# A change to a kernel

A Trainium2 kernel in raw Bass. Each change is traced through the code before it is run; then its result is given, and at the end why.

## The inputs

From the reference program:

~~~python
kernel_name = 'mk_decoder_postln_d2_seqx_r4_e1c7a7'
~~~

The reference program's inputs, by name, type and shape:

~~~text
x: float32 [8, 256, 256]
ctx_1024: float32 [8, 120, 256]
mask_BxSxS2_ik0: int32 [8, 256, 120]
L0_attn_W_Q: float32 [16, 64, 256]
L0_attn_W_K: float32 [16, 64, 256]
L0_attn_W_V: float32 [16, 64, 256]
L0_attn_W_O: float32 [16, 256, 64]
L0_xattn_W: float32 [256, 256]
L0_xattn_b: float32 [256]
L0_ffn_gate_w: float32 [256, 8]
L0_ffn_dense_1_w: float32 [8, 1024, 256]
L0_ffn_dense_1_b: float32 [8, 1024]
L0_ffn_dense_2_w: float32 [8, 256, 512]
L0_ffn_dense_2_b: float32 [8, 256]
L1_attn_Wq: float32 [256, 256]
L1_attn_Wk: float32 [256, 256]
L1_attn_Wv: float32 [256, 256]
L1_attn_gate_w: float32 [256, 256]
L1_attn_gate_b: float32 [256]
L1_attn_p_w: float32 [256, 256]
L1_attn_p_b: float32 [256]
L1_attn_out_w: float32 [256, 256]
L1_attn_out_b: float32 [256]
L1_attn_clock_w: float32 [256, 16]
L1_attn_clock_b: float32 [16]
L1_attn_ln1_g: float32 [256]
L1_attn_ln1_b: float32 [256]
L1_attn_ln2_g: float32 [256]
L1_attn_ln2_b: float32 [256]
L1_attn_mlp_w1: float32 [256, 1024]
L1_attn_mlp_b1: float32 [1024]
L1_attn_mlp_w2: float32 [1024, 256]
L1_attn_mlp_b2: float32 [256]
L1_xattn_Wq: float32 [256, 256]
L1_xattn_Wk: float32 [256, 256]
L1_xattn_Wv: float32 [256, 256]
L1_xattn_Wp: float32 [256, 256]
L1_xattn_bp: float32 [256]
L1_ffn_W_r: float32 [256, 256]
L1_ffn_W_k: float32 [256, 256]
L1_ffn_W_v: float32 [256, 256]
L1_ffn_mu_r: float32 [256]
L1_ffn_mu_k: float32 [256]
~~~

## The kernel

This version passes the check below. Parts that the changes do not touch are left out, as marked.

~~~python
import concourse.bass as bass
from concourse import mybir
from contextlib import ExitStack
import numpy as np
F32 = mybir.dt.float32
I32 = mybir.dt.int32
U32 = mybir.dt.uint32
ALU = mybir.AluOpType
ACT = mybir.ActivationFunctionType
AX = mybir.AxisListType
B, S, D = 8, 256, 256
S2 = 120
P = 128
KD = D // P
GB = 2
G = B // GB
GT = GB * S
NT = GT // P
TILES = B * S // P
# ... lines 20 to 23 left out
NE, FF = 8, 512
# ... lines 25 to 27 left out
SLOT_TILES = 2 * B * S // P + NE - 1
# ... lines 29 to 34 left out
class Memory:
# ... lines 36 to 44 left out
    def sem(self, name):
        s = self.free.pop() if self.free else self.ctx.enter_context(self.nc.semaphore(name))
        self.used.append(s)
        return s
# ... lines 49 to 60 left out
class Norm:
    def __init__(self, mem, name, y=None, product=True, turned=True):
        self.stats = mem.sem(f"{name}_stats")
        self.rstd = mem.sem(f"{name}_rstd")
        self.normed = mem.sem(f"{name}_normed")
        if product:
            self.product = mem.sem(f"{name}_product")
            self.added = mem.sem(f"{name}_added")
        if turned:
            self.turned = mem.sem(f"{name}_turned")
            self.copied = mem.sem(f"{name}_copied")
# ... lines 72 to 98 left out
        if t >= 2:
            pe.wait_ge(n.copied, NT * g + t - 1)
        for k in range(KD):
            last = pe.transpose(banks[t % 2][:, k * P:(k + 1) * P], rows(t)[:, k * P:(k + 1) * P], ident)
        last.then_inc(n.turned, 1)
def norm_copy(act, g, n, banks, out):
    for t in range(NT):
        act.wait_ge(n.turned, NT * g + t + 1)
        act.activation(out(t), banks[t % 2][:, 0:D].rearrange("p (k n) -> p k n", k=KD),
                       ACT.Copy).then_inc(n.copied, 1)
def load_expert(sp, dram, keep, e):
    w1, w2, b1, b2 = keep["experts"]
    done = keep["expload"][e % EARLY]
    sp.dma_start(w1[:, e * W1:(e + 1) * W1].rearrange("p (k n) -> p k n", k=KD),
                 dram["w1"].rearrange("e (k p) n -> e p k n", p=P)[e]).then_inc(done, 16)
    sp.dma_start(w2[:, e * W2:(e + 1) * W2].rearrange("p (k n) -> p k n", k=FC),
                 dram["w2"].rearrange("e (k p) n -> e p k n", p=P)[e]).then_inc(done, 16)
    sp.dma_start(b2[:, e * D:(e + 1) * D], dram["b2"][e:e + 1, :].to_broadcast([P, D])).then_inc(done, 16)
def attention_layers(nc, dram, memory, keep):
    with ExitStack() as ctx:
        sb = memory.take
        bank = memory.bank
        sem = memory.sem
        w1, w2, b1, b2 = keep["experts"]
        ident = keep["ident"]
        wq, wk, wv = (sb([P, KD, E0]) for _ in range(3))
        wo = sb([P, PAIRS0, D])
        wx = sb([P, KD, D])
        bx = sb([P, KD])
        gate_w = sb([P, KD, NE])
        minus_half, eps = sb([P, NT]), sb([P, NT])
        mask0 = sb([P, CAUSAL])
        xg, xt = sb([P, NT, D]), sb([P, KD, GT])
        qt, kt = sb([P, PAIRS0, GT]), sb([P, PAIRS0, GT])
        v = sb([P, NT, E0])
        SLOTS0 = 4
        prob = sb([P, SLOTS0, 2, CAUSAL])
        mx, negmax, rowsum, inv = (sb([P, SLOTS0, 2, 2]) for _ in range(4))
        memory.mark = max(memory.mark, keep["behind"])
        OH = 2 * NT
        turning = sb([P, 2 * OH * P])
        probt = cut(turning, 0, (2, 2, CAUSAL))
        ohlow, ohhigh = cut(turning, 0, (OH, P)), cut(turning, OH * P, (OH, P))
        zt = sb([P, PAIRS0, GT])
        x1, x1t = sb([P, NT, D]), sb([P, KD, GT])
        mem, memt = sb([S2, GB, D]), sb([P, KD, GB, S2])
        maski, maskf = sb([P, NT, S2], I32), sb([P, NT, S2])
        qx = sb([P, KD, GT])
        probx, probxt = sb([P, NT, S2]), sb([S2, NT, P])
        mxx, negx, sumx, invx = (sb([P, NT]) for _ in range(4))
        x2t = sb([P, KD, GT])
        score8, top8 = sb([P, NT, NE]), sb([P, NT, 8])
        at8 = sb([P, NT, 8], U32)
        gd, ge, gq = (sb([P, NT]) for _ in range(3))
        lane, earlier, ones = sb([P, P]), sb([P, P]), sb([P, P])
        token, expert, number = sb([P, TILES]), sb([P, NT, NE]), sb([P, SLOT_TILES])
        both, running = sb([P, NT, NE]), sb([P, TILES + 1, NE])
        picked, high = sb([P, 2, NT, NE]), sb([P, 2, NT])
        code, low = sb([P, 2, TILES]), sb([P, 2, TILES])
        length, end, spare = sb([P, NE]), sb([P, NE]), sb([P, NE])
        passed = sb([P, SLOT_TILES, NE - 1])
        owner, column = sb([P, SLOT_TILES]), sb([P, SLOT_TILES])
        index, table = sb([P, 1]), sb([P, P])
        ROUND = 1.5 * 2 ** 23
        REGION = B * S // P
        qweights, kweights, vweights = (sem(f"a_{n}weights") for n in "qkv")
        weights, xloaded, loaded, const, rowsout = (sem(f"a_{n}") for n in ("weights", "xloaded", "loaded", "const", "rowsout"))
        chunk, ev_act, ev_dve = sem("chunk"), sem("ev_act"), sem("ev_dve")
        scores, shifted, exped, probs = sem("scores"), sem("shifted"), sem("exped"), sem("probs")
        tposed, tcopied, heads, zcopied = sem("tposed"), sem("tcopied"), sem("heads"), sem("zcopied")
        xmm, qxr, masked, inverted = sem("xmm"), sem("qxr"), sem("masked"), sem("inverted")
# ... lines 170 to 176 stand in the diff
        turned = memory.psum[:, 1024:2048].rearrange("p (b n) -> p b n", b=2)[:, :, 0:CAUSAL]
        QK = 2 * PAIRS0
        VC = NT * (E0 // 512)
        NCH = QK + VC
        HALF = NCH // 2
        LOADS = 3 + GB
        TURN1, QUERIES, LOGITS, TURNX, SUMS, TURN2, GATE = 3, 5, 7, 10, 12, 15, 17
        CHOOSE, COUNT, RANK = 19, 21, 23
        block = ctx.enter_context(nc.Block())
        def tok(t):
            return slice(t * P, (t + 1) * P)
        def x2(g, t):
            return keep["x"][:, NT * g + t, :]
        @block.sync
        def _(sp):
            def load_x(g):
                sp.dma_start(xt[:, :, :], dram["xt"].rearrange("(k p) n -> p k n", p=P)[:, :, bass.ts(g, GT)]).then_inc(xloaded, 16)
            def load_rest(g):
                sp.dma_start(xg[:, :, :], dram["x"].rearrange("(g t p) n -> g p t n", p=P, t=NT)[g]).then_inc(loaded, 16)
                sp.dma_start(maski[:, :, :], dram["mask"].rearrange("(g t p) n -> g p t n", p=P, t=NT)[g]).then_inc(loaded, 16)
                sp.dma_start(mem[:, :, :], dram["ctx"].rearrange("(g b) s n -> g s b n", b=GB)[g]).then_inc(loaded, 16)
                for b in range(GB):
                    sp.dma_start(memt[:, :, b, :], dram["ctxt"].rearrange("(g b) (k p) s -> g b p k s", b=GB, p=P)[g, b]).then_inc(loaded, 16)
            load_x(0)
            for dst, src, done in ((wq, dram["wq0"], qweights), (wk, dram["wk0"], kweights), (wv, dram["wv0"], vweights),
                                   (wo, dram["wo0"], weights), (wx, dram["wx0"], weights), (gate_w, dram["gate"], weights)):
                sp.dma_start(dst[:, :, :], src.rearrange("(k p) n -> p k n", p=P)).then_inc(done, 16)
            sp.dma_start(bx[:, :], dram["bx0"]).then_inc(weights, 16)
            load_rest(0)
            for g in range(G):
                if g + 1 < G:
                    sp.wait_ge(chunk, NCH * g + NCH)
                    load_x(g + 1)
                else:
                    sp.wait_ge(zcopied, UNITS * G)
                    sp.dma_start(b1[:, :, :], dram["b1"].rearrange("p (e c) -> p e c", e=NE)).then_inc(keep["b1load"], 16)
                    for e in range(EARLY):
                        load_expert(sp, dram, keep, e)
                for t in range(NT):
                    sp.wait_ge(n2.normed, NT * g + t + 1)
                    sp.dma_start(dram["x2"].rearrange("(i p) n -> i p n", p=P)[NT * g + t], x2(g, t)).then_inc(rowsout, 16)
                if g + 1 < G:
                    sp.wait_ge(n1.added, NT * g + NT)
                    sp.wait_ge(masked, g + 1)
                    sp.wait_ge(xlogit, NT * g + NT)
                    sp.wait_ge(n2.product, NT * g + NT)
                    load_rest(g + 1)
            sp.wait_ge(rowsout, 16 * NT * G)
        @block.gpsimd
        def _(pool):
            pool.memset(ident[:, :], 0.0)
            pool.memset(mask0[:, :], 0.0)
            pool.memset(minus_half[:, :], -0.5)
            pool.memset(eps[:, :], EPS)
            pool.drain()
            pool.affine_select(out=ident[:, :], in_=ident[:, :], compare_op=ALU.not_equal, fill=1.0, base=0,
                               pattern=[[-1, P]], channel_multiplier=1)
            for c in (0, S):
                pool.affine_select(out=mask0[:, c:c + P], in_=mask0[:, c:c + P], compare_op=ALU.is_ge,
                                   fill=-1e10, base=0, pattern=[[-1, P]], channel_multiplier=1)
            pool.drain()
            pool.nop().then_inc(const, 1)
            pool.memset(earlier[:, :], 1.0)
            pool.memset(ones[:, :], 1.0)
            for v, pattern, step in ((lane, [[1, P]], 0), (number, [[1, SLOT_TILES]], 0), (token, [[P, TILES]], 1), (index, [[1, 1]], 1)):
                pool.iota(v[:, :], pattern=pattern, base=0, channel_multiplier=step, allow_small_or_imprecise_dtypes=True)
            pool.iota(expert[:, :, :], pattern=[[0, NT], [1, NE]], base=0, channel_multiplier=0,
                      allow_small_or_imprecise_dtypes=True)
            pool.drain()
            pool.affine_select(out=earlier[:, :], in_=earlier[:, :], compare_op=ALU.is_ge, fill=0.0, base=-1,
                               pattern=[[1, P]], channel_multiplier=-1)
            pool.drain()
            pool.nop().then_inc(tables, 1)
            def one_hot(n, both_parts=True):
                r, t = n % 2, n // 2
                if n >= OH:
                    pool.wait_ge(placed, n - OH + 1)
                pool.tensor_scalar(ohlow[:, n % OH, :], lane[:, :], low[:, r, t:t + 1], None, ALU.is_equal).then_inc(hotlow, 1)
                if both_parts:
                    pool.tensor_scalar(ohhigh[:, n % OH, :], lane[:, :], code[:, r, t:t + 1], token[:, t:t + 1],
                                       ALU.is_equal, ALU.mult).then_inc(hothigh, 1)
            for g in range(G):
# ... lines 259 to 265 left out
                if g == G - 1:
                    pool.wait_ge(ranked, G - 1)
                    pool.wait_ge(heads, UNITS * G)
                    for n in range(OH):
                        one_hot(n)
                norm_rstd(pool, g, n1, eps[:, :], minus_half[:, :])
                if g == G - 1:
                    for n in range(OH, 2 * OH):
                        one_hot(n)
                norm_rstd(pool, g, n2, eps[:, :], minus_half[:, :])
            for n in range(2 * OH, 3 * OH):
                one_hot(n)
            pool.wait_ge(ranked, G)
            for n in range(3 * OH, 4 * OH):
                one_hot(n, both_parts=False)
        @block.tensor
        def _(pe):
# ... lines 283 to 310 left out
                if j >= 1:
                    pe.wait_ge(tcopied, UNITS * g + j)
                for n in range(2):
                    for k, c in enumerate((0, P, S)):
                        last = pe.transpose(bank[2 + n][:, k * P:(k + 1) * P],
                                            prob[:, j % SLOTS0, n, c:c + P], ident[:, :])
                last.then_inc(tposed, 1)
            def unit_heads(g, j):
                b, m = j // PAIRS0, j % PAIRS0
                pe.wait_ge(tcopied, UNITS * g + j + 1)
                if j >= 2:
                    pe.wait_ge(zcopied, UNITS * g + j - 1)
                for k, queries, probs_of in ((0, slice(0, S), slice(0, S)), (1, slice(P, S), slice(S, S + P))):
                    for n in range(2):
                        h = 2 * m + n
                        last = pe.matmul(bank[4 + j % 2][DH0 * n:DH0 * n + DH0, queries], v[:, 2 * b + k, h * DH0:(h + 1) * DH0],
                                         probt[:, j % 2, n, probs_of], start=k == 0, stop=k == 1)
                last.then_inc(heads, 1)
            def turn(g, n, rows, banks):
                for t in range(NT):
                    pe.wait_ge(n.normed, NT * g + t + 1)
                    if t >= 2:
                        pe.wait_ge(n.copied, NT * g + t - 1)
                    for k in range(KD):
                        last = pe.transpose(bank[banks[t % 2]][:, tok(k)], rows(t)[:, tok(k)], ident[:, :])
                    last.then_inc(n.turned, 1)
            def tail_queries(g):
                pe.wait_ge(n1.copied, NT * g + NT)
                for c in range(KD):
                    for k in range(KD):
                        last = pe.matmul(bank[4 + c][:, :], wx[:, k, tok(c)], x1t[:, k, :], start=k == 0, stop=k == KD - 1)
                    last.then_inc(xmm, 1)
            def tail_logits(g):
                pe.wait_ge(qxr, KD * g + KD)
                pe.wait_ge(loaded, 16 * LOADS * (g + 1))
                for t in range(NT):
                    if t >= 2:
                        pe.wait_ge(xshift, NT * g + t - 1)
                    for k in range(KD):
                        last = pe.matmul(bank[6 + t % 2][:, 0:S2], qx[:, k, tok(t)], memt[:, k, t // 2, :],
                                         start=k == 0, stop=k == KD - 1)
                    last.then_inc(xlogit, 1)
            def tail_turn(g):
                for t in range(NT):
                    pe.wait_ge(xexp, NT * g + t + 1)
                    if t >= 2:
                        pe.wait_ge(xtc, NT * g + t - 1)
                    pe.transpose(bank[2 + t % 2][0:S2, 0:P], probx[:, t, :], ident[:, :]).then_inc(xtp, 1)
            def tail_sums(g):
                for t in range(NT):
                    pe.wait_ge(xtc, NT * g + t + 1)
                    if t >= 2:
                        pe.wait_ge(n2.added, NT * g + t - 1)
                    pe.matmul(bank[4 + t % 2][:, 0:D], probxt[:, t, :], mem[:, t // 2, :],
                              start=True, stop=True).then_inc(n2.product, 1)
            def tail_gate(g):
                pe.wait_ge(xtc, NT * g + NT)
                for t in range(NT):
                    pe.wait_ge(n2.copied, NT * g + t + 1)
                    for k in range(KD):
                        last = pe.matmul(bank[2][:, t * NE:(t + 1) * NE], x2t[:, k, tok(t)], gate_w[:, k, :],
                                         start=k == 0, stop=k == KD - 1)
                last.then_inc(gmm, 1)
            def count(g):
                pe.wait_ge(chosen, g + 1)
                if g == 0:
                    pe.wait_ge(tables, 1)
                pe.wait_ge(xtc, NT * g + NT)
                pe.matmul(bank[3][:, 0:NT * NE], earlier[:, :], both[:, :, :].rearrange("p t e -> p (t e)"), start=True, stop=False)
                last = pe.matmul(bank[3][:, 0:NT * NE], ones[:, :], running[:, NT * g:NT * (g + 1), :].rearrange("p t e -> p (t e)"),
                                 start=False, stop=True)
# ... lines 382 to 391 stand in the diff
            for c in range(NCH):
                project(0, c)
            for g in range(G):
                pe.wait_ge(ev_act, HALF * (g + 1))
                pe.wait_ge(ev_dve, HALF * (g + 1))
                if g >= 1:
                    pe.wait_ge(n2.copied, NT * g)
                    pe.wait_ge(n2.added, NT * g)
                    pe.wait_ge(gread, g)
                    pe.wait_ge(ranked, g)
                for i in range(UNITS + 4):
                    if i < UNITS:
                        unit_scores(g, i)
                    if 3 <= i < UNITS + 3:
                        unit_turn(g, i - 3)
                    if i >= 4:
                        unit_heads(g, i - 4)
                pe.wait_ge(zcopied, UNITS * g + UNITS)
                if g == 0:
                    pe.wait_ge(weights, 4 * 16)
                for t in range(NT):
                    if t >= 2:
                        pe.wait_ge(n1.added, NT * g + t - 1)
                    for m in range(PAIRS0):
                        last = pe.matmul(bank[6 + t % 2][:, 0:D], zt[:, m, tok(t)], wo[:, m, :],
                                         start=m == 0, stop=m == PAIRS0 - 1)
                    last.then_inc(n1.product, 1)
                if g == G - 1:
                    place(0)
                for c in range(NCH + 1):
                    if c == TURN1:
                        turn(g, n1, lambda t: x1[:, t, :], (2, 3))
                    if c == QUERIES:
                        tail_queries(g)
                    if c == LOGITS:
                        pe.wait_ge(n1.added, NT * g + NT)
                        tail_logits(g)
                    if c == TURNX:
                        tail_turn(g)
                    if c == SUMS:
                        tail_sums(g)
                    if c == TURN2:
                        if g == G - 1:
                            place(OH)
                        pe.wait_ge(xshift, NT * g + NT)
                        turn(g, n2, lambda t: x2(g, t), (6, 7))
# ... lines 438 to 446 stand in the diff
            pe.wait_ge(gathered, 1)
            pe.wait_ge(selected, 1)
            pe.matmul(bank[1][:, 0:SLOT_TILES], table[:, :], passed[:, :, 0], start=True, stop=True).then_inc(sourced, 1)
        def target(c):
            if c < QK:
                return (qt if c < PAIRS0 else kt)[:, c % PAIRS0, :]
            c -= QK
            return v[:, c // 2, (c % 2) * 512:(c % 2 + 1) * 512]
        @block.scalar
        def _(act):
            def leave(g, c):
                act.wait_ge(chunk, NCH * g + c + 1)
                act.activation(target(c), bank[c % 2][:, :], ACT.Copy).then_inc(ev_act, 1)
            def rows_copy(g, n, banks, out):
                for t in range(NT):
                    act.wait_ge(n.turned, NT * g + t + 1)
                    act.activation(out[:, :, tok(t)], bank[banks[t % 2]][:, 0:D].rearrange("p (k n) -> p k n", k=KD),
                                   ACT.Copy).then_inc(n.copied, 1)
            for c in range(0, NCH, 2):
                leave(0, c)
            for g in range(G):
                for i in range(UNITS + 5):
                    if i < UNITS:
                        act.wait_ge(shifted, UNITS * g + i + 1)
                        for n in range(2):
                            for t in range(2):
                                c = slice(t * P, t * P + P * (t + 1))
                                last = act.activation(prob[:, i % SLOTS0, n, c], prob[:, i % SLOTS0, n, c], ACT.Exp,
                                                      bias=negmax[:, i % SLOTS0, n, t:t + 1], scale=DH0 ** -0.5,
                                                      accum_out=rowsum[:, i % SLOTS0, n, t:t + 1])
                        last.then_inc(exped, 1)
                    j = i - 5
                    if 0 <= j < UNITS:
                        b, m = j // PAIRS0, j % PAIRS0
                        act.wait_ge(heads, UNITS * g + j + 1)
                        act.activation(zt[:, m, b * S:(b + 1) * S], bank[4 + j % 2][:, 0:S], ACT.Copy).then_inc(zcopied, 1)
                if g == 0:
                    act.wait_ge(weights, 4 * 16)
                for c in range(NCH + 1):
                    if c == TURN1:
                        rows_copy(g, n1, (2, 3), x1t)
                    if c == QUERIES:
                        act.wait_ge(xmm, KD * g + 1)
                        act.activation(qx[:, 0, :], bank[4][:, :], ACT.Identity, bias=bx[:, 0:1]).then_inc(qxr, 1)
                    if c == LOGITS:
                        for t in range(NT):
                            act.wait_ge(xshift, NT * g + t + 1)
                            act.activation(probx[:, t, :], probx[:, t, :], ACT.Exp, bias=negx[:, t:t + 1],
                                           accum_out=sumx[:, t:t + 1]).then_inc(xexp, 1)
                    if c == TURNX:
                        for t in range(NT):
                            act.wait_ge(xtp, NT * g + t + 1)
                            act.activation(probxt[:, t, :], bank[2 + t % 2][0:S2, 0:P], ACT.Copy).then_inc(xtc, 1)
                    if c == TURN2:
                        rows_copy(g, n2, (6, 7), x2t)
                    if c == GATE:
                        act.wait_ge(gdiff, g + 1)
                        act.activation(ge[:, :], gd[:, :], ACT.Exp).then_inc(gexp, 1)
                    if c < NCH and c % 2 == 0 and g + 1 < G:
                        leave(g + 1, c)
        @block.vector
        def _(dve):
            def leave(g, c):
                dve.wait_ge(chunk, NCH * g + c + 1)
                dve.tensor_copy(target(c), bank[c % 2][:, :]).then_inc(ev_dve, 1)
            def choose(g):
                tiles = slice(NT * g, NT * (g + 1))
                if g == 0:
                    dve.wait_ge(tables, 1)
                    dve.memset(running[:, 0, :], 0.0)
                dve.drain()
                for r in range(2):
                    dve.tensor_tensor(keep["chosen"][:, r, tiles, :], expert[:, :, :],
                                      keep["at"][:, tiles, r:r + 1].to_broadcast([P, NT, NE]), ALU.is_equal)
# ... lines 521 to 526 left out
            def rank(g):
# ... lines 528 to 533 left out
                place, at = keep["rank"][:, :, tiles], keep["at"][:, tiles, :].rearrange("p t r -> p r t")
                dve.tensor_reduce(place, picked[:, :, :, :], AX.X, ALU.add)
                dve.drain()
                dve.tensor_scalar(high[:, :, :], place, -(P - 1) / 2, 1 / P, ALU.add, ALU.mult)
# ... lines 538 to 542 left out
                dve.scalar_tensor_tensor(low[:, :, tiles], high[:, :, :], -float(P), place, ALU.mult, ALU.add)
# ... lines 544 to 546 left out
            def columns():
# ... lines 548 to 557 left out
                dve.tensor_tensor(passed[:, :, :], number[:, :].unsqueeze(2).to_broadcast([P, SLOT_TILES, NE - 1]),
# ... lines 559 to 567 left out
                dve.tensor_tensor(column[:, :], column[:, :], number[:, :], ALU.add)
                dve.drain()
                dve.tensor_scalar(passed[:, :, 0], column[:, :], index[:, 0:1], None, ALU.is_equal).then_inc(selected, 1)
# ... lines 571 to 573 left out
            for g in range(G):
# ... lines 575 to 584 left out
                                dve.tensor_tensor_reduce(out=prob[:, i % SLOTS0, n, c], in0=bank[SCORES[i % 2][n]][:, c], in1=mask0[:, c],
                                                         scale=1.0, scalar=-3e38, op0=ALU.add, op1=ALU.max,
                                                         accum_out=mx[:, i % SLOTS0, n, t:t + 1])
                        dve.drain()
                        dve.tensor_scalar(negmax[:, i % SLOTS0, :, :], mx[:, i % SLOTS0, :, :], -DH0 ** -0.5, None,
                                          ALU.mult).then_inc(shifted, 1)
                    j = i - 1
                    if 0 <= j < UNITS:
                        dve.wait_ge(exped, UNITS * g + j + 1)
                        dve.reciprocal(inv[:, j % SLOTS0, :, :], rowsum[:, j % SLOTS0, :, :]).then_inc(inverted, 1)
                    j = i - 3
                    if 0 <= j < UNITS:
                        dve.wait_ge(tposed, UNITS * g + j + 1)
                        if j >= 2:
                            dve.wait_ge(heads, UNITS * g + j - 1)
                        dve.tensor_copy(probt[:, j % 2, :, :], turned).then_inc(tcopied, 1)
                for t in range(NT):
                    dve.wait_ge(n1.product, NT * g + t + 1)
                    dve.tensor_tensor(n1.y[:, t, :], bank[6 + t % 2][:, 0:D], xg[:, t, :], ALU.add).then_inc(n1.added, 1)
                    norm_tile_stats(dve, g, n1, t)
                for c in range(NCH + 1):
                    if c == TURN1 - 2:
                        norm_rows(dve, g, n1, lambda t: x1[:, t, :])
                    if c == QUERIES:
                        if g == 0:
                            dve.wait_ge(weights, 4 * 16)
                        dve.wait_ge(xmm, KD * g + KD)
                        dve.tensor_scalar(qx[:, 1, :], bank[5][:, :], bx[:, 1:2], None, ALU.add).then_inc(qxr, 1)
                    if c == LOGITS:
                        for t in range(NT):
                            dve.drain()
                            dve.wait_ge(xlogit, NT * g + t + 1)
                            dve.tensor_tensor_reduce(out=probx[:, t, :], in0=bank[6 + t % 2][:, 0:S2], in1=maskf[:, t, :],
                                                     scale=1.0, scalar=-3e38, op0=ALU.add, op1=ALU.max, accum_out=mxx[:, t:t + 1])
                            dve.drain()
                            dve.tensor_scalar(negx[:, t:t + 1], mxx[:, t:t + 1], -1.0, None, ALU.mult).then_inc(xshift, 1)
                    if c == SUMS:
                        dve.wait_ge(xexp, NT * g + NT)
                        dve.reciprocal(invx[:, :], sumx[:, :])
                        dve.drain()
                        for t in range(NT):
                            dve.wait_ge(n2.product, NT * g + t + 1)
                            dve.scalar_tensor_tensor(n2.y[:, t, :], bank[4 + t % 2][:, 0:D], invx[:, t:t + 1], x1[:, t, :],
                                                     ALU.mult, ALU.add).then_inc(n2.added, 1)
                            norm_tile_stats(dve, g, n2, t)
                        norm_rows(dve, g, n2, lambda t: x2(g, t))
                    if c == GATE:
                        dve.wait_ge(gmm, g + 1)
                        dve.tensor_copy(score8[:, :, :], bank[2][:, 0:NT * NE].rearrange("p (t e) -> p t e", t=NT)).then_inc(gread, 1)
                        dve.drain()
                        for t in range(NT):
                            dve.max(top8[:, t, :], score8[:, t, :])
                        dve.drain()
                        for t in range(NT):
                            dve.max_index(at8[:, t, :], top8[:, t, :], score8[:, t, :])
                        dve.tensor_tensor(gd[:, :], top8[:, :, 1], top8[:, :, 0], ALU.subtract).then_inc(gdiff, 1)
                        dve.drain()
                        dve.tensor_copy(keep["at"][:, NT * g:NT * (g + 1), :], at8[:, :, 0:2])
                    if c == CHOOSE:
                        choose(g)
                        first, second = (keep["weight"][:, NT * g:NT * (g + 1), r] for r in range(2))
                        dve.wait_ge(gexp, g + 1)
                        dve.tensor_scalar(gq[:, :], ge[:, :], 1.0, None, ALU.add)
                        dve.drain()
                        dve.reciprocal(first, gq[:, :])
                        dve.drain()
                        dve.tensor_tensor(second, first, ge[:, :], ALU.mult)
                    if c == RANK:
                        rank(g)
                    if c < NCH and c % 2 and g + 1 < G:
                        leave(g + 1, c)
            for n in range(3 * OH, 4 * OH):
# ... lines 657 to 663 stand in the diff
            dve.wait_ge(sourced, 1)
            dve.tensor_copy(keep["source"][:, :], bank[1][:, 0:SLOT_TILES])
def expert_layer(nc, dram, memory, keep):
    with ExitStack() as ctx:
        sb = memory.take
        bank = memory.bank
        sem = memory.sem
        alone = memory.alone
        w1, w2, b1, b2 = keep["experts"]
        bias = b1[:, :, :].rearrange("p e c -> p (e c)")
        ident, chosen, rank, base, owneri, source = (keep[n] for n in ("ident", "chosen", "rank", "base", "owner", "source"))
        first = sb([P, 2, TILES])
        ARRIVING = 20
        rows, rowst = sb([P, 2, D]), sb([P, 2, KD, P])
        gate, value, sig = (sb([P, FF]) for _ in range(3))
        hidden, wfix = sb([P, 2, FF]), sb([P, 2, W1])
        y = sb([P, 2, D])
        expload, b1load, ready = keep["expload"], keep["b1load"], sem("e_ready")
        rturned, rcopied = sem("rturned"), sem("rcopied")
        gathered, ystored = ([sem(f"{n}{s}") for s in range(2)] for n in ("gathered", "ystored"))
        upgate, upvalue, clipped, gated, mixed, hready = (sem(n) for n in ("upgate", "upvalue", "clipped", "gated", "mixed", "hready"))
        down, yread, wcopied = (sem(n) for n in ("down", "yread", "wcopied"))
        BANKG, BANKV, BANKY, BANKR = (0, 1), (2, 3), (4, 5), (6, 7)
        block = ctx.enter_context(nc.Block())
        @block.sync
        def _(sp):
# ... lines 690 to 695 stand in the diff
        def _(pool):
            def gather(j):
                pool.indirect_dma_start(rows[:, j % 2, :], None, dram["x2"][:, :],
                                        bass.IndirectOffsetOnAxis(ap=source[:, j:j + 1], axis=0)).then_inc(gathered[j % 2], 16)
            gather(0)
            gather(1)
# ... lines 702 to 712 stand in the diff
        def _(pe):
            def turn_rows(j):
                pe.wait_ge(gathered[j % 2], 16 * (j // 2) + 16)
                for k in range(KD):
                    last = pe.transpose(bank[BANKR[j % 2]][:, k * P:(k + 1) * P], rows[:, j % 2, k * P:(k + 1) * P], ident[:, :])
                last.then_inc(rturned, 1)
            def owner_of(j):
                return pe.value_load(owneri[0:1, j:j + 1], min_val=0, max_val=NE - 1)
            def up(j, half):
                if half == 0:
                    pe.wait_ge(rcopied, j + 1)
                    pe.wait_ge(wcopied, j + 1)
                for c in range(FC):
                    for k in range(KD):
                        last = pe.matmul(bank[(BANKG, BANKV)[half][j % 2]][:, c * P:(c + 1) * P],
                                         wfix[:, j % 2, k * 2 * FF + half * FF + c * P:k * 2 * FF + half * FF + (c + 1) * P], rowst[:, j % 2, k, :],
                                         start=k == 0, stop=k == KD - 1)
                last.then_inc((upgate, upvalue)[half], 1)
            def down_product(j, e):
                pe.wait_ge(hready, j + 1)
                if j >= 2:
                    pe.wait_ge(yread, j - 1)
                for k in range(FC):
                    last = pe.matmul(bank[BANKY[j % 2]][:, 0:D], hidden[:, j % 2, k * P:(k + 1) * P], w2[:, bass.ds(e * W2 + k * D, D)],
                                     start=k == 0, stop=k == FC - 1)
                last.then_inc(down, 1)
            turn_rows(0)
            up(0, 0)
            up(0, 1)
            turn_rows(1)
            e = owner_of(0)
            for j in range(SLOT_TILES):
                if j + 1 < SLOT_TILES:
                    up(j + 1, 0)
                    up(j + 1, 1)
                if j + 2 < SLOT_TILES:
                    turn_rows(j + 2)
                down_product(j, e)
                if j + 1 < SLOT_TILES:
                    e = owner_of(j + 1)
        @block.scalar
        def _(act):
            def copy_rows(j):
                act.wait_ge(rturned, j + 1)
                act.activation(rowst[:, j % 2, :, :], bank[BANKR[j % 2]][:, 0:D].rearrange("p (k n) -> p k n", k=KD), ACT.Copy).then_inc(rcopied, 1)
            def sigmoid(j):
                act.wait_ge(clipped, j + 1)
                act.activation(sig[:, :], gate[:, :], ACT.Sigmoid, scale=1.702).then_inc(gated, 1)
            def copy_weights(j):
                e = act.value_load(owneri[0:1, j:j + 1], min_val=0, max_val=NE - 1)
                if j < ARRIVING:
                    act.wait_ge(ready, e + 1)
                    act.sem_inc(alone, 1)
                elif j == ARRIVING:
                    act.wait_ge(ready, NE)
                if j >= 2:
                    act.wait_ge(upvalue, j - 1)
                act.activation(wfix[:, j % 2, :], w1[:, bass.ds(e * W1, W1)], ACT.Copy).then_inc(wcopied, 1)
            copy_weights(0)
            copy_rows(0)
            sigmoid(0)
            copy_weights(1)
            copy_rows(1)
            for j in range(SLOT_TILES):
                if j + 2 < SLOT_TILES:
                    copy_weights(j + 2)
                if j + 1 < SLOT_TILES:
                    sigmoid(j + 1)
                if j + 2 < SLOT_TILES:
                    copy_rows(j + 2)
                act.wait_ge(yread, j + 1)
                act.dma_start(dram["y2"].rearrange("(j p) n -> p j n", p=P)[:, j, :], y[:, j % 2, :]).then_inc(ystored[j % 2], 16)
        @block.vector
        def _(dve):
# ... lines 787 to 791 left out
            dve.tensor_reduce(first[:, :, :], chosen[:, :, :, :], AX.X, ALU.add)
            dve.drain()
            dve.scalar_tensor_tensor(rank[:, :, :], first[:, :, :], float(P), rank[:, :, :], ALU.mult, ALU.add)
# ... lines 795 to 798 left out
            def step(j, e):
# ... lines 800 to 802 left out
                for c in range(FC):
                    last = dve.tensor_scalar(gate[:, c * P:(c + 1) * P], bank[BANKG[s]][:, c * P:(c + 1) * P],
# ... lines 805 to 811 left out
                dve.wait_ge(mixed, j + 1)
                dve.scalar_tensor_tensor(hidden[:, s, :], value[:, :], -8.0, sig[:, :], ALU.max, ALU.mult).then_inc(hready, 1)
# ... lines 814 to 826 left out
def last_layers(nc, dram, memory, keep):
    with ExitStack() as ctx:
# ... lines 829 to 831 left out
        sem = memory.sem
# ... lines 833 to 879 left out
        early, weights, rows, loaded, const, stored = (sem(f"l_{n}") for n in ("early", "weights", "rows", "loaded", "const", "stored"))
        backed = [sem(f"backed{n}") for n in range(2 * NT)]
        fmm, fmread, qkmm, sqd, vmm, vcop = (sem(n) for n in ("fmm", "fmread", "qkmm", "sqd", "vmm", "vcop"))
        lgate, clr, gcr, ginv, uready, clogged, pmaxed, pexp, sumr, lsum, qsum, qfr, kfr = (sem(n) for n in (
            "lgate", "clr", "gcr", "ginv", "uready", "clogged", "pmaxed", "pexp", "sumr", "lsum", "qsum", "qfr", "kfr"))
        ssready, rnr, turning, swung, roped = (sem(n) for n in ("ssready", "rnr", "turning", "swung", "roped"))
        qktp, qkt, s1, s1m, s1e, av1, utc, ttp, ogr, ogtp, ogc = (sem(n) for n in (
            "qktp", "qkt", "s1", "s1m", "s1e", "av1", "utc", "ttp", "ogr", "ogtp", "ogc"))
        biased0, biased1, biased2, m1mm, m1g = (sem(n) for n in ("biased0", "biased1", "biased2", "m1mm", "m1g"))
        xq, xqr, xkm, xkr, xvm, xvr, xs, xshift, xe, xp, xtp, xtc, xav, xz = (sem("l_" + n) for n in (
            "xq", "xqr", "xkm", "xkr", "xvm", "xvr", "xs", "xshift", "xe", "xp", "xtp", "xtc", "xav", "xz"))
        apart, mixed, kmm, relu, kact, rmm, rsig = (sem("l_" + n) for n in ("apart", "mixed", "kmm", "relu", "kact", "rmm", "rsig"))
# ... lines 892 to 896 left out
        PERIODS = G + 2
# ... lines 898 to 906 left out
        def stages(p):
            front = p if p < G else None
            middle = p - 1 if 0 <= p - 1 < G else None
            rear = p - 2 if 0 <= p - 2 < G else None
            return front, middle, rear
        @block.sync
        def _(sp):
            def load(done, pairs):
                for dst, src in pairs:
                    sp.dma_start(dst[:, :, :], dram[src].rearrange("(k p) n -> p k n", p=P)).then_inc(done, 16)
            sp.dma_start(bm1[:, :], dram["bm1"]).then_inc(rows, 16)
            sp.dma_start(cols[:, :, :], dram["cols"]).then_inc(rows, 16)
            sp.dma_start(rope[:, :, :], dram["rope"]).then_inc(rows, 16)
            sp.dma_start(parity[:, :], dram["parity"]).then_inc(rows, 16)
            sp.dma_start(brow[:, :, :], dram["rows"].rearrange("(o r) n -> o r n", o=1).to_broadcast([P, 3, D])).then_inc(rows, 16)
            load(early, ((wgate, "wgate"), (wclock, "wclock"), (wpp, "wpp"), (wqk, "wqk"), (wv1, "wv1")))
            sp.wait_ge(n3.stats, 1)
            load(weights, ((wout, "wout"), (wm1, "wm1"), (wm2, "wm2"), (wxq, "wxq"), (wxk, "wxk"), (wxv, "wxv"), (wxp, "wxp"),
                           (wr, "wr"), (wk2, "wk2"), (wv2, "wv2")))
            def store(g):
                for t in range(NT):
                    sp.wait_ge(n8.normed, NT * g + t + 1)
                    sp.dma_start(dram["out"].rearrange("(i p) n -> i p n", p=P)[NT * g + t], x(g, t)).then_inc(stored, 16)
            for p in range(PERIODS):
# ... lines 931 to 933 left out
                if a is not None:
                    if a >= 1:
                        sp.wait_ge(xvm, GB * a)
                    for b in range(GB):
                        sp.dma_start(memt[:, :, b * S2:(b + 1) * S2], dram["ctxt"].rearrange("(g b) (k p) s -> g b p k s", b=GB, p=P)[a, b]).then_inc(loaded, 16)
            store(G - 1)
            sp.wait_ge(stored, 16 * NT * G)
        @block.gpsimd
        def _(pool):
# ... lines 943 to 987 left out
            for p in range(PERIODS):
# ... lines 989 to 1009 left out
                if a is not None and a + 1 < G:
                    pool.wait_ge(vmm, NT * a + NT)
                    gather(a + 1)
                if a is not None:
# ... lines 1014 to 1016 left out
                    if a + 1 < G:
# ... lines 1018 to 1025 left out
        def _(pe):
# ... lines 1027 to 1060 left out
            def scores(g, units):
                q = units[0] // 2
                b, m, odd = q // 4, q % 4 // 2, q % 2
                first = units[0] - 1 if len(units) == 1 else units[0]
                if first >= 1:
                    pe.wait_ge(s1e, PAIRS1 * g + first)
# ... lines 1067 to 1117 left out
            def down(g, first, last):
                for i in range(first, last):
# ... lines 1120 to 1146 left out
            for p in range(PERIODS):
# ... lines 1148 to 1247 left out
                if z is not None:
                    pe.wait_ge(mixed, 2 * z + 1)
                    for c in range(KD):
                        product(bank[6 + c][:, :], [(wk2[:, k, tok(c)], xk[:, k, :]) for k in range(KD)]).then_inc(kmm, 1)
                    pe.wait_ge(mixed, 2 * z + 2)
# ... lines 1253 to 1290 left out
                else:
# ... lines 1292 to 1307 left out
                    if a + 1 < G:
# ... lines 1309 to 1311 left out
        def _(act):
# ... lines 1313 to 1391 left out
            for p in range(PERIODS):
# ... lines 1393 to 1484 left out
                if z is not None:
                    act.wait_ge(mixed, 2 * z + 2)
# ... lines 1487 to 1509 left out
                if a is not None:
                    if a + 1 < G:
# ... lines 1512 to 1514 left out
                for b in range(2):
                    if a is not None and a + 1 < G:
# ... lines 1517 to 1520 left out
        def _(dve):
# ... lines 1522 to 1551 left out
            def mix(g, mu, dst):
# ... lines 1553 to 1558 left out
                last.then_inc(mixed, 1)
            def sums(dst, first, second, op0):
                for m in range(KD):
                    for b in range(GB):
                        part = slice(b * S, (b + 1) * S)
                        last = dve.tensor_tensor_scan(dst[:, m, part], ones[:, :] if first is None else first[:, m, part],
# ... lines 1565 to 1631 left out
            for p in range(PERIODS):
# ... lines 1633 to 1733 left out
                else:
                    for q in range(QUADS1):
# ... lines 1736 to 1746 left out
                        if a + 1 < G:
# ... lines 1748 to 1761 left out
            for b in range(2):
                normalise(G - 1, n8, lambda t: x(G - 1, t), b)
def decoder(nc, dram):
    with ExitStack() as ctx:
# ... lines 1766 to 1774 left out
        first = memory.mark
        keep["experts"] = (memory.take([P, NE * W1]), memory.take([P, NE * W2]), memory.take([P, NE, 2 * FC]), memory.take([P, NE * D]))
        keep["behind"] = memory.mark
        keep["expload"] = [memory.sem(f"expload{n}") for n in range(EARLY)]
        keep["b1load"] = memory.sem("b1load")
        memory.mark = first
# ... lines 1781 to 1788 left out
def laid_out(a):
# ... lines 1790 to 1802 left out
    return {
# ... lines 1804 to 1807 left out
        "wx0": t(a["L0_xattn_W"]), "bx0": columns(a["L0_xattn_b"]), "gate": a["L0_ffn_gate_w"],
# ... lines 1809 to 1839 left out
~~~

## The check

Each version is built for the chip and then run in the instruction-level simulator with its race detector on. The run must end, and the outputs must be finite and agree with the reference within bounds. A version can fail by a data race, a semaphore race, a deadlock, NaN or inf, wrong values, a read of memory that it has not written, or a refusal by the build. The simulator fills memory that was never written with NaN and refuses most reads of bytes that still belong to an earlier tile.

## Change 1, to the kernel above

~~~diff
--- before.py
+++ after.py
@@ -170,7 +170,8 @@
         xlogit, xshift, xexp, xtp, xtc = (sem(n) for n in ("xlogit", "xshift", "xexp", "xtp", "xtc"))
         gmm, gread, gdiff, gexp = sem("gmm"), sem("gread"), sem("gdiff"), sem("gexp")
         tables, chosen, counted, ranked = sem("tables"), sem("chosen"), sem("counted"), sem("ranked")
-        hotlow, hothigh, placed, gathered, selected, sourced = (sem(n) for n in ("hotlow", "hothigh", "placed", "tabled", "selected", "sourced"))
+        hotlow, hothigh, lasthigh, placed, gathered, selected, sourced = (sem(n) for n in (
+            "hotlow", "hothigh", "lasthigh", "placed", "tabled", "selected", "sourced"))
         n1, n2 = Norm(memory, "n1"), Norm(memory, "n2")
         UNITS = GB * PAIRS0
         SCORES = ((0, 1), (6, 7))
@@ -382,10 +383,13 @@
                 if g == G - 1:
                     last = pe.matmul(bank[3][:, NT * NE:NT * NE + NE], ones[:, :], running[:, TILES, :], start=True, stop=True)
                 last.then_inc(counted, 1)
-            def place(first):
-                for n in range(first, first + OH):
+            def place(first, number=OH):
+                for n in range(first, first + number):
                     pe.wait_ge(hotlow, n + 1)
-                    pe.wait_ge(hothigh, n + 1)
+                    if n < 3 * OH:
+                        pe.wait_ge(hothigh, n + 1)
+                    else:
+                        pe.wait_ge(lasthigh, n - 3 * OH + 1)
                     pe.matmul(bank[0][:, 0:P], ohhigh[:, n % OH, :], ohlow[:, n % OH, :],
                               start=n == 0, stop=n == 4 * OH - 1).then_inc(placed, 1)
             pe.wait_ge(const, 1)
@@ -438,9 +442,11 @@
                     if c == GATE:
                         tail_gate(g)
                         if g == G - 1:
-                            place(2 * OH)
+                            place(2 * OH, OH // 2)
                     if c == COUNT:
                         count(g)
+                        if g == G - 1:
+                            place(2 * OH + OH // 2, OH // 2)
                     if c < NCH and g + 1 < G:
                         project(g + 1, c)
             place(3 * OH)
@@ -657,7 +663,7 @@
                 r, t = n % 2, n // 2
                 dve.wait_ge(placed, n - OH + 1)
                 dve.tensor_scalar(ohhigh[:, n % OH, :], lane[:, :], code[:, r, t:t + 1], token[:, t:t + 1],
-                                  ALU.is_equal, ALU.mult).then_inc(hothigh, 1)
+                                  ALU.is_equal, ALU.mult).then_inc(lasthigh, 1)
             columns()
             dve.wait_ge(placed, 4 * OH)
             dve.tensor_copy(table[:, :], bank[0][:, 0:P]).then_inc(gathered, 1)
@@ -690,6 +696,9 @@
             for e in range(NE):
                 sp.wait_ge(expload[e % EARLY], 48 * (e // EARLY + 1))
                 sp.sem_inc(ready, 1)
+                if e == 0:
+                    sp.wait_ge(gathered[0], 16)
+                    sp.wait_ge(gathered[1], 16)
                 if e + EARLY < NE:
                     load_expert(sp, dram, keep, e + EARLY)
         @block.gpsimd
@@ -702,11 +711,11 @@
             for done in keep["cleared"]:
                 pool.sem_clear(done)
             for j in range(SLOT_TILES):
-                pool.wait_ge(gated, j + 1)
-                pool.tensor_tensor(sig[:, :], gate[:, :], sig[:, :], ALU.mult).then_inc(mixed, 1)
                 if j + 2 < SLOT_TILES:
                     pool.wait_ge(rturned, j + 1)
                     gather(j + 2)
+                pool.wait_ge(gated, j + 1)
+                pool.tensor_tensor(sig[:, :], gate[:, :], sig[:, :], ALU.mult).then_inc(mixed, 1)
             for s in range(2):
                 pool.wait_ge(ystored[s], 16 * ((SLOT_TILES + 1 - s) // 2))
         @block.tensor
~~~

### Trace

1. The diff, hunk by hunk.
 - a. Attention semaphores: `lasthigh` is added (tuple of seven names, seven strings).
 - b. `place(first, number=OH)`: for n < 3*OH it waits on `hothigh`, otherwise on `lasthigh` at n - 3*OH + 1. It writes bank 0 and reads `ohhigh` and `ohlow`, slot n % OH.
 - c. PE, last group: GATE places only OH // 2, and COUNT places the other half after `count(g)`.
 - d. DVE tail: the increment moves from `hothigh` to `lasthigh`.
 - e. Expert SP: after `ready` for e = 0, it waits for `gathered[0]` and `gathered[1]` at 16.
 - f. Expert Pool loop: `gather(j + 2)` with its wait on `rturned` moves ahead of the wait on `gated` and the multiply.

2. Constants. B = 8, S = 256, GB = 2 give G = 4, GT = 512, NT = 4, TILES = 16, so OH = 8 and there are 4*OH = 32 placements. SLOT_TILES = 32 + 7 = 39. `sem` takes a freed semaphore or a new one. The attention layer names 57 after the change, the expert layer 16. The last layer names roughly 75 plus its norms, and pops the free list first. Reuse keeps the number down: the free list exists for that purpose, and one more freed name is one more to pop. The lines that free and that fill `keep["cleared"]` are left out.

3. Counts of `hothigh` and `lasthigh`. Pool calls `one_hot(n)` with both parts for n = 0..7, 8..15 and 16..23, so `hothigh` ends at 24. The calls for 24..31 use `both_parts=False` and raise only `hotlow`, which ends at 32. DVE runs n = 24..31, raising `lasthigh` to 8. PE waits `hothigh` 1..24 for n = 0..23 and `lasthigh` 1 at n = 24, 8 at n = 31. Every wait has its increment, and each semaphore now has one incrementing engine. This closes.

4. Does the name `number` break anything? The parameter shadows the SBUF tile `number` only inside `place`, whose body never reads the tile. `columns` and Pool's iota use the outer one. No effect.

5. Coverage of placements on PE in g = 3: `place(0)` does 0..7, `place(OH)` 8..15, `place(2 * OH, OH // 2)` 16..19, `place(2 * OH + OH // 2, OH // 2)` 20..23, `place(3 * OH)` 24..31. Each n occurs once, in order. `start=n == 0` and `stop=n == 31` are unchanged.

6. Can `count(3)` between 19 and 20 disturb the accumulation in bank 0? It writes `bank[3]` only, and the Trainium skill's PSUM page limits a first matmul's clearing to the bank holding its output. `project(g + 1, c)`, which uses banks 0 and 1 by the drains in `leave`, does not run for g = 3. The sum in bank 0 survives.

7. Does the split deadlock? PE at n = 16 needs `hothigh` 17. Pool's `one_hot(16)` waits `placed` 9, reached in `place(OH)` at TURN2. For n = 20 Pool waits `placed` 13, for n = 23 `placed` 16, all before GATE. Pool reaches `pool.wait_ge(ranked, G)` only after 23, so it never holds back the second half. DVE reaches `choose(3)` after `gmm` and `gexp`, and `gmm` is raised in `tail_gate` before the placement. PE's `count(3)` then raises `counted`, `rank(3)` raises `ranked`, and Pool and DVE make 24..31. DVE waits `placed` 17 for n = 24, given at n = 16, and 24 for n = 31, given at n = 23. No cycle.

8. Are slots overwritten early? DVE at n = 24 writes `ohhigh` slot 0, last read by matmul 16, covered by `placed` 17. Pool's `ohlow` at 24 uses the same wait. At n = 20 Pool writes slot 4, covered by `placed` 13. Tiles n // 2 = 8..11 belong to groups 0..2, whose codes are ready by the wait `ranked` at G - 1. Moving 20..23 later changes no writer.

9. SP's new waits. `gather(0)` and `gather(1)` stand at the head of Pool's shown stream, with no wait on `ready` before them, so they raise `gathered[0]` and `gathered[1]` to 16. SP therefore resumes and issues the remaining loads. ACT's `act.wait_ge(ready, e + 1)` may wait longer, but neither first gather needs ACT. No hang.

10. Can SP's wait at 16 be met by a mixture of DMAs? The Trainium skill's DMA page warns that two DMAs in flight on one semaphore can fill each other's count. `gather(2)` also raises `gathered[0]`, but Pool first waits `rturned` 1, raised by `turn_rows(0)` after PE waited `gathered[0]` at 16. `gather(3)` follows `rturned` 2 likewise. So 16 comes only from the first gather. SP may look when the value is already 32; the threshold still holds and SP takes no data from it. The next increments are unordered with SP's waits but follow the one that each wait counts; how the detector treats that is not shown in code.

11. The moved gather and `rows`. `gather(j + 2)` writes slot j % 2. Its reader is `turn_rows(j)`, whose last transpose raises `rturned` to j + 1; transposes complete in order. Middle trip j = 10: Pool waits `rturned` 11, writes slot 0 with tile 12, and PE waits `gathered[0]` at 16*6 + 16 = 112, the seventh even gather. The guard stays with the gather.

12. Can waiting on `rturned` before multiplying deadlock? At j = 0 and 1, `turn_rows(0)` and `turn_rows(1)` need no `mixed`: `up(0)` needs `rcopied` 1 and `wcopied` 1, which precede `sigmoid(0)` and follow nothing from Pool but the gather. At general j, `turn_rows(j)` follows `up(j - 1, ...)` in PE's trip j - 2, after `down_product(j - 3)`. That needs `hready` j - 2, hence `mixed` j - 2, from Pool's trip j - 3. `up(j - 1)` needs `rcopied` j, behind `sigmoid(j - 2)`, which needs `clipped` j - 1; DVE gives it after step j - 3, again `mixed` j - 2. Both are earlier Pool trips. Also `gathered` for tile j was issued in trip j - 2. No cycle.

13. Did anything rely on the gather coming after `mixed`? An earlier gather lets `turn_rows(j + 2)` start sooner, writing `BANKR[j % 2]`. PE has by then passed `rcopied` j + 2 in `up(j + 1, 0)`, so `copy_rows(j)` is done. The `rowst` slot is rewritten by `copy_rows(j + 2)` after `rturned` j + 3, past `up(j)` in PE order. `sig` and `gate` keep their waits `gated` and `mixed`. Last trips: j = 36 gathers tile 38; 37 and 38 only multiply. `ystored` totals are untouched.

14. Weighing. No count, slot or wait order fails in the printed lines. The riskiest new access is the earlier `gather(j + 2)` into `rows`, closed by `pool.wait_ge(rturned, j + 1)`, which still precedes it. The residual doubt is SP's extra wait on a DMA semaphore that later gathers keep raising, followed by the unseen clearing list. The forecast is a pass.

Verdict before the run: it passes the check (chance of passing: 83 in 100).

### Result

The version passed the check. It also gave the right result on a Trainium2 chip.

## Why change 1 passed

A near version failed with a semaphore race:

~~~text
SemaphoreRace: DVE (I-4726) increments semaphore 142:hothigh from 24 to 25 and is not ordered after PE (I-2539)'s wait for it >= 21, which can be met by Pool (I-459) (incremented it to 21) and also by this update: on hardware the wait may pass after either.
~~~

From that version to this one:

~~~diff
--- before.py
+++ after.py
@@ -171,5 +171,6 @@
         gmm, gread, gdiff, gexp = sem("gmm"), sem("gread"), sem("gdiff"), sem("gexp")
         tables, chosen, counted, ranked = sem("tables"), sem("chosen"), sem("counted"), sem("ranked")
-        hotlow, hothigh, placed, gathered, selected, sourced = (sem(n) for n in ("hotlow", "hothigh", "placed", "tabled", "selected", "sourced"))
+        hotlow, hothigh, lasthigh, placed, gathered, selected, sourced = (sem(n) for n in (
+            "hotlow", "hothigh", "lasthigh", "placed", "tabled", "selected", "sourced"))
         n1, n2 = Norm(memory, "n1"), Norm(memory, "n2")
         UNITS = GB * PAIRS0
@@ -386,5 +387,8 @@
                 for n in range(first, first + number):
                     pe.wait_ge(hotlow, n + 1)
-                    pe.wait_ge(hothigh, n + 1)
+                    if n < 3 * OH:
+                        pe.wait_ge(hothigh, n + 1)
+                    else:
+                        pe.wait_ge(lasthigh, n - 3 * OH + 1)
                     pe.matmul(bank[0][:, 0:P], ohhigh[:, n % OH, :], ohlow[:, n % OH, :],
                               start=n == 0, stop=n == 4 * OH - 1).then_inc(placed, 1)
@@ -660,5 +664,5 @@
                 dve.wait_ge(placed, n - OH + 1)
                 dve.tensor_scalar(ohhigh[:, n % OH, :], lane[:, :], code[:, r, t:t + 1], token[:, t:t + 1],
-                                  ALU.is_equal, ALU.mult).then_inc(hothigh, 1)
+                                  ALU.is_equal, ALU.mult).then_inc(lasthigh, 1)
             columns()
             dve.wait_ge(placed, 4 * OH)
@@ -694,5 +698,6 @@
                 sp.sem_inc(ready, 1)
                 if e == 0:
-                    sp.wait_ge(rturned, 2)
+                    sp.wait_ge(gathered[0], 16)
+                    sp.wait_ge(gathered[1], 16)
                 if e + EARLY < NE:
                     load_expert(sp, dram, keep, e + EARLY)
~~~

The riskiest place is the split of `place(2 * OH)`. PE now meets its `hothigh` waits for n = 20..23 after `count(g)`. DVE's tail loop is held by `dve.wait_ge(placed, n - OH + 1)`; for n = 24 that is 17, given by matmul 16, so it says nothing about PE's wait at n = 20.

The near version let that DVE loop raise `hothigh` too. Its message names this: DVE (I-4726) takes `hothigh` from 24 to 25, not ordered after PE (I-2539)'s wait for >= 21, which Pool (I-459) can meet. The rule behind the message: a wait must not be meetable by an update that is ordered neither after it nor after the increments it counted.

Here the DVE loop ends in `.then_inc(lasthigh, 1)`, and PE waits `lasthigh, n - 3 * OH + 1` for n = 24..31. Pool alone raises `hothigh` to 24, DVE alone raises `lasthigh` to 8.

The original kernel shared `hothigh` safely: all of 16..23 was placed before `count(g)`, and DVE's tail loop follows `rank(3)`, which likely waits on `counted` in left-out lines. On a chip the near version could let PE pass before Pool's `ohhigh` for n = 20 is written (not run).

The trace in hindsight. The forecast was right. Step 3 decided it: "each semaphore now has one incrementing engine". The trace did not see why that was needed: the split moves PE's waits for n = 20..23 past `count(g)`. Step 8 looked only at writers there.

Step 7, "DVE reaches choose(3) after gmm and gexp": `choose(g)` is called before `dve.wait_ge(gexp, g + 1)`.

Step 8, "Tiles n // 2 = 8..11 belong to groups 0..2": with NT = 4 they are all group 2, still covered by `ranked` at G - 1.

Step 7's `ranked` from `rank(3)` and step 12's "DVE gives it after step j - 3" rest on left-out lines. The passing run settles step 10's doubt about SP's waits and step 2's semaphore supply. Step 14 named the moved `gather(j + 2)` as the riskiest new access, but the near version's fault was at the split placement.

To carry over. When a consumer's waits are moved past a point that ordered a second engine's increments of the same semaphore, check whether those increments can now meet the moved waits; a separate semaphore per incrementing engine removed that here.
